# A change to a kernel

A Trainium2 kernel in raw Bass. Each change is traced through the code before it is run; then its result is given, and at the end why.

## The inputs

From the reference program:

~~~python
kernel_name = 'mk_gps_d1_gnn_r8_a27c6f'
~~~

The reference program's inputs, by name, type and shape:

~~~text
x: float32 [12500, 256]
src: int32 [212500]
dst: int32 [212500]
edge_weight: float32 [212500]
L0_gnn_W1: float32 [256, 256]
L0_gnn_b1: float32 [256]
L0_gnn_W2: float32 [256, 256]
L0_gnn_b2: float32 [256]
L0_mix_Wq: float32 [256, 256]
L0_mix_Wk: float32 [256, 256]
L0_mix_Wv: float32 [256, 256]
L0_mix_Wm: float32 [256, 256]
L0_mix_W1: float32 [512, 512]
L0_mix_W2: float32 [512, 256]
L0_mix_g1: float32 [256]
L0_mix_b1: float32 [256]
L0_mix_g2: float32 [256]
L0_mix_b2: float32 [256]
L0_ffn_gate_w: float32 [256, 8]
L0_ffn_gate_b: float32 [8]
L0_ffn_w1: float32 [8, 256, 1024]
L0_ffn_b1: float32 [8, 1024]
L0_ffn_w2: float32 [8, 1024, 256]
L0_ffn_b2: float32 [8, 256]
~~~

## The kernel

This version passes the check below. Parts that the changes do not touch are left out, as marked.

~~~python
import concourse.bass as bass
from concourse import mybir
from contextlib import ExitStack
import numpy as np
F32 = mybir.dt.float32
I32 = mybir.dt.int32
U8 = mybir.dt.uint8
ALU = mybir.AluOpType
ACT = mybir.ActivationFunctionType
AX = mybir.AxisListType
P = 128
N = 12500
D = 256
KD = D // P
# ... lines 15 to 18 left out
BANKS = TURN // SUB
SLOTS = GROUP * TURN
TURNS = -(-E // (P * SLOTS))
NCH = TURNS * SLOTS
NT = TURNS
NP = NT * P
WIN = 64
# ... lines 26 to 31 left out
BANK = 512
KVS = P + 1
F1 = 512
NE = 8
F = 1024
FC = F // P
CAP = -(-5 * N // (4 * NE))
# ... lines 39 to 50 stand in the diff
SPARE = UNITS * P
AGG = SPARE + WIN
TABLES = "natural_log_exp_and_others"
# ... lines 54 to 61 stand in the diff
def semaphores(nc, ctx, suffix=""):
    taken = []
    def sem(name):
        taken.append(nc.alloc_semaphore(name=f"{name}{suffix}"))
        return taken[-1]
    def clear():
        nc.clear_and_free_semaphores(taken)
        nc.all_engine_barrier()
    ctx.callback(clear)
    return sem
# ... lines 72 to 74 left out
    return nc.values_load_multi_w_load_instructions(of, engines=(engine,), min_val=0, max_val=most)[1]
def two_by_two(engine, loops, body, peeled=1):
# ... lines 77 to 84 left out
def prepare(nc, m):
    with ExitStack() as ctx:
        def sb(name, shape, dt):
            return ctx.enter_context(nc.sbuf_tensor(name, shape, dt))
        sem = semaphores(nc, ctx)
        rows = sb("ln_rows", [P, PSLOTS, PB, D], F32)
# ... lines 91 to 115 left out
        x_loaded = [sem(f"x_loaded{s}") for s in range(PSLOTS)]
# ... lines 117 to 121 left out
        xn_stored = [sem(f"xn_stored{s}") for s in range(PSLOTS)]
# ... lines 123 to 135 left out
        loops = n_blocks // PSLOTS
# ... lines 137 to 149 left out
        with nc.Block("prepare") as block:
            @block.sync
            def _(sp):
                sp.dma_start(dst_rows[:, :, :],
                             m.in_dst_rows.rearrange("t (g e) -> t g e", g=TURN)).then_inc(edges_loaded, 16)
                sp.dma_start(dst_i[:, :], m.in_dst).then_inc(edges_loaded, 16)
                for s in range(PSLOTS):
                    sp.dma_start(rows[:, s, :, :], x_blocks[s]).then_inc(x_loaded[s], 16)
                with sp.Fori(1, loops) as i:
                    for s in range(PSLOTS):
                        sp.wait_ge(xn_done, i * PSLOTS + (s + 1 - PSLOTS))
                        sp.dma_start(rows[:, s, :, :],
                                     x_blocks[bass.ds(i * PSLOTS + s, 1)].rearrange("b p j f -> (b p) j f")
                                     ).then_inc(x_loaded[s], 16)
                for to, of in consts:
                    sp.dma_start(to, of).then_inc(consts_loaded, 16)
                sp.wait_ge(consts_loaded, 16 * len(consts))
            @block.scalar
            def _(act):
# ... lines 169 to 173 left out
                with act.Fori(0, loops) as i:
                    for s in range(PSLOTS):
                        act.wait_ge(mv_done, i * PSLOTS + s + 1)
                        nc.scalar.activation(sd[:, s, :], mv[:, s, :, 1], ACT.Sqrt,
                                             bias=m.eps[:, 0:1]).then_inc(sd_done, 1)
# ... lines 179 to 187 left out
            def _(pool):
# ... lines 189 to 194 left out
                nc.gpsimd.affine_select(out=m.ident[:, :], in_=m.zeros[:, 0:P], compare_op=ALU.not_equal, fill=1.0,
                                        base=0, pattern=[[-1, P]], channel_multiplier=1).then_inc(iotas_done, 1)
                nc.gpsimd.affine_select(out=m.upto[:, :], in_=m.ones[:, :], compare_op=ALU.is_ge, fill=0.0,
                                        base=0, pattern=[[1, P]], channel_multiplier=-1).then_inc(iotas_done, 1)
# ... lines 199 to 210 left out
            def _(dve):
# ... lines 212 to 276 left out
                nc.vector.tensor_tensor_scan(more_sum[:, :], more_one[:, :], more_f[:, :], 0.0,
                                             ALU.mult, ALU.add).then_inc(tables_done, 1)
# ... lines 279 to 285 left out
                nc.vector.tensor_scalar(m.ln1_gh[:, :], m.ln1_gh[:, :], -0.5, None, ALU.mult).then_inc(tables_done, 1)
                nc.vector.tensor_scalar(m.ln2_gh[:, :], m.ln2_gh[:, :], -0.5, None, ALU.mult).then_inc(tables_done, 1)
                nc.vector.tensor_scalar(m.ln2_b[:, :], m.ln2_b[:, :], -1.0, None, ALU.add).then_inc(tables_done, 1)
                wait_apart(dve, early_ready, 2, m.passed)
                dve.wait_ge(tables_done, 15)
def gather(nc, m, layer, source, mixer, denser):
    with ExitStack() as ctx:
        def sb(name, shape, dt=F32):
            return ctx.enter_context(nc.sbuf_tensor(f"{name}{layer}", shape, dt))
        sem = semaphores(nc, ctx, layer)
# ... lines 296 to 303 left out
        rows = sb("rows", [P, 2, SLOTS, D])
# ... lines 305 to 310 left out
        rows_loaded = [[sem(f"rows_loaded{u}{b}_") for b in range(BANKS)] for u in range(2)]
# ... lines 312 to 324 left out
        loops = TURNS // 2
# ... lines 326 to 342 left out
        with nc.Block(f"gather{layer}") as block:
            @block.sync
            def _(sp):
# ... lines 346 to 350 left out
                def turn(i, u):
                    sp.wait_ge(rows_loaded[u][BANKS - 1], 16 * GROUP * SUB * i)
# ... lines 353 to 364 left out
                mix.load_past(sp)
                for u in range(2):
# ... lines 367 to 373 stand in the diff
                    for u in range(2):
                        pool.wait_ge(idx_loaded[u], 16 * i + 16)
                        wait_apart(pool, rows_used[u], i + 1, m.pool_passed)
                        for k in range(SLOTS):
                            nc.gpsimd.indirect_dma_start(
                                out=rows[:, u, k, :], out_offset=None, in_=source,
                                in_offset=bass.IndirectOffsetOnAxis(ap=idx[:, u, k:k + 1], axis=0)
                            ).then_inc(rows_loaded[u][k // (GROUP * SUB)], 16)
            @block.vector
            def _(dve):
                def take(t, u):
                    nc.vector.tensor_copy(rel_now[:, u, :], m.dst_rel[:, bass.ds(t * SLOTS, SLOTS)]
                                          ).then_inc(rel_ready, 1)
                    nc.vector.tensor_copy(wgt_now[:, u, :], m.wgt[:, bass.ds(t * SLOTS, SLOTS)]
                                          ).then_inc(rel_ready, 1)
                    dve.wait_ge(rel_ready, 2 * t + 2)
                    selection(u).then_inc(sel_ready, 1)
# ... lines 391 to 395 left out
                def turn(i, u):
# ... lines 397 to 399 left out
                    if not before_first(i, u, 1):
                        dve.wait_ge(summed, t)
                        dve.sem_inc(m.passed, 1)
# ... lines 403 to 409 left out
                    wait_apart(dve, summed, t + 1, m.passed)
# ... lines 411 to 414 left out
                    wait_apart(dve, added, t * TURN + TURN, m.passed)
                    with dve.If(first < end):
                        with dve.Fori(first, end) as w:
                            nc.vector.tensor_scalar(rel_now[:, u, :], rel_now[:, u, :], float(-WIN), None,
                                                    ALU.add).then_inc(further_step, 1)
# ... lines 420 to 422 left out
                            for g in range(TURN):
                                at = low[g] + (w - first + 1) * WIN
                                inside = at <= SPARE
                                at = dve.snap(inside * at + (1 - inside) * SPARE).with_bounds(min_val=0, max_val=SPARE)
                                add_window(g, at).then_inc(further_step, 1)
                                wait_apart(dve, further_step, further_steps * w + g + 2, m.passed)
                    dve.sem_inc(turn_added, 1)
# ... lines 430 to 434 left out
            def _(act):
                mix.act_begin(act)
                def turn(i, u):
                    dense.act(act, i, u, 0, turn_added)
                    mix.act(act, i, u, 0)
                    dense.act(act, i, u, 1, turn_added)
                    mix.act(act, i, u, 1)
                    dense.act(act, i, u, 2, turn_added)
                    mix.act(act, i, u, 2)
                two_by_two(act, loops, turn, dense.peeled)
                mix.act_end(act)
                dense.act_end(act, turn_added)
            @block.tensor
            def _(pe):
                pe.sem_inc(rows_used[0], 1)
                mix.pe_begin(pe)
                dense.pe_begin(pe)
                def turn(i, u):
# ... lines 453 to 455 left out
                    if not before_first(i, u, 1):
                        wait_apart(pe, turn_added, t, m.pe_passed)
                    wait_apart(pe, sel_ready, t + 1, m.pe_passed)
                    for g in range(TURN):
                        if g % SUB == 0:
                            pe.wait_ge(rows_loaded[u][g // SUB], 16 * GROUP * SUB * (i + 1))
# ... lines 462 to 478 left out
def dense_first(nc, m, sb, sem, ps, shared):
# ... lines 480 to 488 left out
    weights_loaded = sem("g1_weights_loaded")
# ... lines 490 to 504 left out
    def take(dve, j, u):
        dve.wait_ge(z_ready, 2 * j + (u + 1))
        nc.vector.tensor_tensor(pre[:, :], z, b_g1[:, :], ALU.add).then_inc(pre_ready, 1)
# ... lines 508 to 540 left out
        first, end = left(sp)
# ... lines 542 to 556 left out
        first, end = left(pe)
# ... lines 558 to 576 left out
        first, end = left(dve)
# ... lines 578 to 594 left out
        first, end = left(act)
# ... lines 596 to 601 left out
    dense.load_weights, dense.sp, dense.sp_end = load_weights, sp, sp_end
# ... lines 603 to 606 left out
def keys_values(nc, m, sb, sem, ps, shared):
# ... lines 608 to 616 left out
    turned = ps("kv_turned", KD, P)
    proj = [ps(f"kv_proj{n}_", 1, D) for n in range(2)]
    total = ps("kv_total", KD, KVS)
    weights_loaded = sem("kv_weights_loaded")
# ... lines 621 to 632 left out
    def load(sp, t, u):
        sp.dma_start(tile[:, u, :], m.xn[bass.ds(t * P, P), :]).then_inc(tile_loaded[u], 16)
    def load_weights(sp):
        for to, of in ((w_k, m.in_w_k), (w_v, m.in_w_v)):
            sp.dma_start(to[:, :, :], of.rearrange("(k p) n -> p k n", p=P)).then_inc(weights_loaded, 16)
    def free(sp, i, u):
        sp.wait_ge(tile_turned, 2 * i + (u + 1))
    def pe_begin(pe):
        pe.wait_ge(weights_loaded, 32)
# ... lines 642 to 664 left out
    def dve(dve, i, u, place):
# ... lines 666 to 669 left out
        if place == 2:
            dve.wait_ge(k_exp_ready, t + 1)
            nc.vector.scalar_tensor_tensor(keys[:, :], proj[0][:, 0, :], 0.0, k_exp[:, :],
                                           ALU.max, ALU.add).then_inc(keys_ready, 1)
    def act(act, i, u, place):
# ... lines 675 to 683 stand in the diff
        nc.scalar.copy(values[:, :, 0:P], proj[1][:, 0, :].rearrange("p (k n) -> p k n", k=KD)).then_inc(values_ready, 1)
        nc.scalar.copy(values[:, :, P:KVS],
                       m.valid[:, bass.ds(t, 1)].rearrange("p (o n) -> p o n", o=1).to_broadcast([P, KD, 1])
# ... lines 687 to 692 left out
            def _(dve):
                dve.wait_ge(total_done, 1)
                nc.vector.memset(m.kv[:, :, :], 0.0).then_inc(kv_zeroed, 1)
                dve.wait_ge(kv_zeroed, 1)
                for j in range(HC):
                    head = slice(j * HD, (j + 1) * HD)
                    nc.vector.tensor_scalar(m.kv[head, :, head], total[head, :, head], 1.0 / N, None, ALU.mult)
                    nc.vector.tensor_copy(m.kv[head, :, P + j:P + j + 1], total[head, :, P:KVS]).then_inc(kv_done, 1)
                dve.wait_ge(kv_done, HC)
    mix.load, mix.free, mix.pe_begin, mix.pe, mix.pe_end = load, free, pe_begin, pe, pe_end
    mix.dve, mix.act, mix.after = dve, act, after
# ... lines 704 to 707 left out
def attend(nc, m, sb, sem, ps, shared):
# ... lines 709 to 718 left out
    hidden = sb("hidden", [P, F1 // P, P])
    scaled = sb("scaled", [P, D])
    result = sb("result", [P, 2, D])
# ... lines 722 to 733 left out
    hidden_ps = ps("hidden_ps", F1 // P, P)
# ... lines 735 to 764 left out
    def load(sp, t, u):
        sp.dma_start(tile[:, u, :], m.xn[bass.ds(t * P, P), :]).then_inc(tile_loaded[u], 16)
# ... lines 767 to 937 left out
    mix.load, mix.free, mix.store, mix.stored = load, free, store, all_stored
# ... lines 939 to 942 left out
    mix.after = lambda: None
    return mix
def dense_second(nc, m, sb, sem, ps, shared):
# ... lines 946 to 954 left out
    xf = sb("xf_rows", [P, 2, D])
# ... lines 956 to 964 left out
    weights_loaded = sem("g2_weights_loaded")
# ... lines 966 to 1026 left out
    def take(dve, j, u):
        dve.wait_ge(z_ready, count(j, u) + 1)
        nc.vector.tensor_tensor(pre[:, :], z[:, 0, :], b_g2[:, :], ALU.add).then_inc(pre_ready, 1)
# ... lines 1030 to 1067 left out
    def load(sp, j, u, n, fresh):
        if not fresh:
            sp.wait_ge(x2_ready, count(j, u) - 1)
        sp.dma_start(x_in[:, u, :], m.x[bass.ds(n * P, P), :]).then_inc(x_loaded[u], 16)
        sp.dma_start(mix_in[:, u, :], m.mix[bass.ds(n * P, P), :]).then_inc(mix_loaded[u], 16)
# ... lines 1073 to 1090 left out
        after = pair(j + 1, u, 1)
# ... lines 1092 to 1105 left out
        first, end = left(sp)
# ... lines 1107 to 1114 left out
    def pe_begin(pe):
        pe.wait_ge(weights_loaded, 32)
        pe.sem_inc(m.pe_passed, 1)
    def pe_step(pe, j, u, c):
        if c is None or 3 <= c < UNITS + 3:
            gate_products(pe, *pair(j, u, 3), c == 3)
        if c is None or 2 <= c < UNITS + 2:
            if c is None or c >= 3:
                wait_apart(pe, pre_ready, count(j, u) if c is None or c < UNITS else UNITS, m.pe_passed)
            turn_rows(pe, *pair(j, u, 2))
        elif c == 1:
            wait_apart(pe, pre_ready, 1, m.pe_passed)
# ... lines 1127 to 1136 left out
        first, end = left(pe)
# ... lines 1138 to 1143 left out
    def dve_begin(dve):
        nc.vector.memset(m.logits[:, UNITS:NT, :], 0.0)
        dve.wait_ge(weights_loaded, 32)
        dve.sem_inc(m.passed, 1)
# ... lines 1148 to 1165 left out
        first, end = left(dve)
# ... lines 1167 to 1193 left out
        first, end = left(act)
# ... lines 1195 to 1201 left out
    dense.peeled = LAG // 2 + 2
    dense.load_weights, dense.sp, dense.sp_end = load_weights, sp, sp_end
    dense.pe_begin, dense.pe, dense.pe_end = pe_begin, pe, pe_end
# ... lines 1205 to 1210 stand in the diff
            return ctx.enter_context(nc.sbuf_tensor(name, shape, dt))
        sem = semaphores(nc, ctx)
        def ps(name):
            bank = ctx.enter_context(nc.psum_tensor(name, [P, BANK], F32))
            return bank[:, 0:HALF * NE].rearrange("p (j e) -> p j e", e=NE)
        HALF = NT // 2
# ... lines 1217 to 1223 stand in the diff
        counts = sb("counts", [P, NT, NE])
        ends = sb("ends", [P, NT, NE])
        nth = sb("nth", [P, NT])
        expert_row = sb("expert_row", [P, NT])
        kept = sb("kept", [P, NT])
        row = sb("row", [P, NT])
        one = sb("route_one", [P, NT])
        left_i = sb("left_i", [P, NE], I32)
        left_f = sb("left_f", [P, NE])
        spare_i = sb("spare_i", [P, NT], I32)
        spare_f = sb("spare_f", [P, NT])
        blocks_i = sb("blocks_i", [1, NE], I32)
        blocks_f = sb("blocks_f", [1, NE])
# ... lines 1237 to 1242 stand in the diff
        chosen_ready = sem("chosen_ready")
        counted = sem("counted")
        step = sem("route_step")
        def by_tile(of):
            return of.rearrange("p (j o) -> p j o", o=1).to_broadcast([P, NT, NE])
        def by_expert(of):
            return of.rearrange("p (o e) -> p o e", o=1).to_broadcast([P, NT, NE])
        with nc.Block("route") as block:
            @block.gpsimd
# ... lines 1252 to 1261 stand in the diff
                for k in range(2):
# ... lines 1263 to 1268 stand in the diff
                def link(instruction):
                    count[0] += 1
                    instruction.then_inc(step, 1)
                    dve.wait_ge(step, count[0])
# ... lines 1273 to 1281 stand in the diff
                link(nc.vector.reciprocal(total[:, :], total[:, :]))
                link(nc.vector.tensor_tensor(probs[:, :, :], probs[:, :, :], by_tile(total[:, :]), ALU.mult))
                link(nc.vector.tensor_reduce(top[:, :], probs[:, :, :], AX.X, ALU.max))
# ... lines 1285 to 1289 left out
                nc.vector.tensor_tensor(chosen[:, :, :], chosen[:, :, :], by_tile(m.valid[:, :]),
                                        ALU.mult).then_inc(chosen_ready, 1)
# ... lines 1292 to 1308 left out
                nc.vector.tensor_scalar(kept[:, :], nth[:, :], float(CAP), None, ALU.is_le)
                link(nc.vector.tensor_tensor(row[:, :], expert_row[:, :], nth[:, :], ALU.add))
                link(nc.vector.tensor_tensor(kept[:, :], kept[:, :], m.valid[:, :], ALU.mult))
# ... lines 1312 to 1319 stand in the diff
                link(nc.vector.tensor_scalar(blocks_f[:, :], blocks_i[:, :], 1.0, None, ALU.max))
                link(nc.vector.tensor_tensor_scan(blocks_end[:, :], one[0:1, 0:NE], blocks_f[:, :], 0.0,
# ... lines 1322 to 1376 stand in the diff
            return ctx.enter_context(nc.sbuf_tensor(name, shape, dt))
        sem = semaphores(nc, ctx)
# ... lines 1379 to 1389 stand in the diff
        scaled = sb("y_scaled", [P, TT, D])
        result = sb("y_result", [P, TT, D])
        x2 = sb("x2_of_tokens", [P, TT, D])
        finite = sb("finite", [P, TT, D], U8)
# ... lines 1394 to 1410 stand in the diff
        hidden_done = sem("e_hidden_done")
        by_act = sem("hidden_by_act")
# ... lines 1413 to 1423 stand in the diff
        out_free = sem("out_free")
        setup = sem("experts_setup")
# ... lines 1426 to 1434 stand in the diff
            with engine.Fori(first, end) as n:
                body(e, u, ii, n, first)
            return end
        def each(engine, body):
            with engine.Fori(0, NE // 2) as ii:
                for u in range(2):
                    blocks_of(engine, ii, u, body)
# ... lines 1442 to 1459 stand in the diff
                            in_offset=bass.IndirectOffsetOnAxis(ap=target_i[:, tt:tt + 1], axis=0)
                        ).then_inc(x2_gathered, 16)
                    wait_apart(pool, result_ready, n + 1, m.pool_passed)
                    for tt in range(TT):
                        nc.gpsimd.indirect_dma_start(
                            out=m.out, out_offset=bass.IndirectOffsetOnAxis(ap=target_i[:, tt:tt + 1], axis=0),
# ... lines 1466 to 1516 stand in the diff
                    pe.wait_ge(y_taken, n * TT + TT)
                    for tt in range(TT):
                        for f in range(FC):
                            if tt == 0 and f in (0, FC - 2):
# ... lines 1521 to 1527 stand in the diff
                turn(0)
                each(pe, block_of)
            @block.scalar
            def _(act):
                def copy(n):
                    act.wait_ge(turned, n + 2)
                    nc.scalar.copy(tokens_t[:, :, :], turn_ps[:, :, :]).then_inc(tokens_t_ready, 1)
# ... lines 1535 to 1541 stand in the diff
                each(act, block_of)
# ... lines 1543 to 1548 stand in the diff
                    nc.vector.tensor_scalar(finite[:, :, :], scaled[:, :, :], 0.0, 0.0, ALU.mult, ALU.is_equal)
                    nc.vector.tensor_tensor(nan[:, :, :], scaled[:, :, :], scaled[:, :, :],
                                            ALU.not_equal).then_inc(masks, 1)
                    wait_apart(dve, masks, 3 * n + 1, m.passed)
                    nc.vector.copy_predicated(now, finite[:, :, :], scaled[:, :, :]).then_inc(masks, 1)
                    wait_apart(dve, masks, 3 * n + 2, m.passed)
# ... lines 1555 to 1597 stand in the diff
def program(nc, ins, out, scratch):
    m = Memory()
    (m.x, m.in_src, m.in_dst, m.in_dst_rows, m.in_wgt, m.in_w_g1, m.in_b_g1, m.in_w_g2, m.in_b_g2,
     m.in_w_q, m.in_w_k, m.in_w_v, m.in_w_m, m.in_w_1, m.in_w_2, m.in_ln1_g, m.in_ln1_b, m.in_ln2_g, m.in_ln2_b,
     m.in_gate_w, m.in_gate_b, m.w_e1, m.in_b_e1, m.w_e2, m.in_b_e2) = ins
    m.out = out
    m.xn = scratch("xn", [NP + P, D], F32)
# ... lines 1605 to 1611 stand in the diff
    with ExitStack() as ctx:
        def sb(name, shape, dt=F32):
            return ctx.enter_context(nc.sbuf_tensor(name, shape, dt))
        m.passed = ctx.enter_context(nc.semaphore("passed"))
        m.pool_passed = ctx.enter_context(nc.semaphore("pool_passed"))
# ... lines 1617 to 1623 stand in the diff
        m.again = sb("again", [1, 2], I32)
        m.cols = sb("cols", [P, WIN])
# ... lines 1626 to 1629 left out
        m.zeros = sb("zeros", [P, KD * KVS])
# ... lines 1631 to 1644 left out
        prepare(nc, m)
        with ExitStack() as agg_ctx:
# ... lines 1647 to 1657 stand in the diff
           L0_ffn_w1, L0_ffn_b1, L0_ffn_w2, L0_ffn_b2):
    import concourse.bacc as bacc
# ... lines 1660 to 1685 left out
    def scratch(name, shape, dt):
        return nc.dram_tensor(name, shape, dt, kind=SCRATCH_KIND).ap()
    program(nc, ins, out, scratch)
    return run(nc, [arrays], core_ids=[0]).results[0]["out"][:N]
SCRATCH_KIND = "Internal"
~~~

## The check

Each version is built for the chip and then run in the instruction-level simulator with its race detector on. The run must end, and the outputs must be finite and agree with the reference within bounds. A version can fail by a data race, a semaphore race, a deadlock, NaN or inf, wrong values, a read of memory that it has not written, or a refusal by the build. The simulator fills memory that was never written with NaN and refuses most reads of bytes that still belong to an earlier tile.

## Change 1, to the kernel above

~~~diff
--- before.py
+++ after.py
@@ -39,12 +39,10 @@
 ROWS = -(-CAP // P) * P
 TB = 256
 TRASH = NE * ROWS
-XW = D + 2
-ZERO = -(-(TRASH // P) // TURNS)
+GROUPS = TRASH // P
+HOT = 4
 PB = 2
 PSLOTS = 4
-ST = 2
-SETS = 7
 PAIR = 2
 LAG = 8
 UNITS = 2 * -(-N // (2 * P))
@@ -54,8 +52,9 @@
 LOG_WIN = 6
 LOG_TB = 8
 LOG_SPARE = 3
-assert 1 << LOG_WIN == WIN and 1 << LOG_TB == TB and NP >= N and TURNS % 2 == 0 and NT % (PB * PSLOTS) == 0
-assert UNITS % (SETS * ST) == 0 and UNITS % 2 == 0 and LAG % 2 == 0 and UNITS > TURNS - LAG
+LOG_P = 7
+assert 1 << LOG_WIN == WIN and 1 << LOG_TB == TB and 1 << LOG_P == P and GROUPS == P and NP >= N and TURNS % 2 == 0 and NT % (PB * PSLOTS) == 0
+assert UNITS % 2 == 0 and LAG % 2 == 0 and UNITS > TURNS - LAG
 def wait_apart(engine, semaphore, value, passed):
     engine.wait_ge(semaphore, value)
     engine.sem_inc(passed, 1)
@@ -367,7 +366,6 @@
                     dense.sp(sp, loops - 1, u)
                 mix.stored(sp)
                 dense.sp_end(sp)
-                sp.wait_ge(m.xe_zeroed, 16 * TURNS)
             @block.gpsimd
             def _(pool):
                 with pool.Fori(0, loops) as i:
@@ -675,9 +673,6 @@
         t = 2 * i + u
         if place:
             return
-        act.dma_start(m.xe[bass.ds(t * (ZERO * P), ZERO * P), :].rearrange("(p n) f -> p n f", p=P),
-                      m.zeros[:, 0:XW].rearrange("p (o f) -> p o f", o=1).to_broadcast([P, ZERO, XW])
-                      ).then_inc(m.xe_zeroed, 16)
         act.wait_ge(tile_turned, t + 1)
         nc.scalar.copy(xt[:, :, :], turned[:, :, :]).then_inc(xt_ready, 1)
         act.wait_ge(projected, t + 1)
@@ -1205,6 +1200,12 @@
     dense.dve_begin, dense.dve, dense.dve_end = dve_begin, dve, dve_end
     dense.act, dense.act_end = act, act_end
     return dense
+def load_expert(sp, m, e, u):
+    one = slice(e, e + 1) if isinstance(e, int) else bass.ds(e, 1)
+    sp.dma_start(m.w1[u][:, :, :], m.w_e1[one].rearrange("o (k p) f -> p (o k) f", p=P)).then_inc(m.weights_loaded[u], 16)
+    sp.dma_start(m.w2[u][:, :, :], m.w_e2[one].rearrange("o (k p) f -> p (o k) f", p=P)).then_inc(m.weights_loaded[u], 16)
+    sp.dma_start(m.b1[u][:, :], m.in_b_e1[:, one, :].rearrange("p o f -> p (o f)")).then_inc(m.weights_loaded[u], 16)
+    sp.dma_start(m.b2[u][:, :], m.in_b_e2[one, :].to_broadcast([P, D])).then_inc(m.weights_loaded[u], 16)
 def route(nc, m):
     with ExitStack() as ctx:
         def sb(name, shape, dt=F32):
@@ -1217,7 +1218,21 @@
         probs = sb("probs", [P, NT, NE])
         most = sb("most", [P, NT])
         total = sb("total", [P, NT])
-        top = m.prob
+        top = sb("prob", [P, NT])
+        minus_top = sb("minus_prob", [P, NT])
+        token = sb("token", [P, NT])
+        row_i = sb("row_i", [P, NT], I32)
+        hi_i = sb("row_group_i", [P, NT], I32)
+        hi = sb("row_group", [P, NT])
+        lo = sb("row_in_group", [P, NT])
+        place_i = sb("place_i", [P, P], I32)
+        place = sb("place", [P, P])
+        lo_hot = sb("lo_hot", [P, HOT, P])
+        hi_hot = sb("hi_hot", [P, HOT, 2, P])
+        away = sb("away", [P, HOT, P])
+        spare_row = sb("spare_row_f", [P, GROUPS])
+        empty = sb("empty_slot", [P, GROUPS])
+        slot_f = sb("slot_f", [P, GROUPS])
         marked = sb("marked", [P, NT, NE])
         first = sb("first", [P, NT])
         chosen = sb("chosen", [P, NT, NE])
@@ -1237,6 +1252,13 @@
         blocks_end = sb("blocks_end", [1, NE])
         nth_ps = [ps(f"nth_ps{k}") for k in range(2)]
         count_ps = [ps(f"count_ps{k}") for k in range(2)]
+        slot_ps = ctx.enter_context(nc.psum_tensor("slot_ps", [P, BANK], F32))[:, 0:2 * P].rearrange(
+            "p (k n) -> p k n", k=2)
+        rows_ready = sem("route_rows")
+        away_ready = sem("away_ready")
+        token_hot = sem("token_hot")
+        prob_hot = sem("prob_hot")
+        slots_added = sem("slots_added")
         iotas = sem("route_iotas")
         shifted = sem("route_shifted")
         exps_ready = sem("route_exps")
@@ -1252,10 +1274,29 @@
             def _(pool):
                 nc.gpsimd.iota(left_i[:, :], [[-1, NE]], base=NE, channel_multiplier=0).then_inc(iotas, 1)
                 nc.gpsimd.iota(spare_i[:, :], [[P, NT]], base=TRASH, channel_multiplier=1).then_inc(iotas, 1)
+                nc.gpsimd.iota(place_i[:, :], [[1, P]], base=0, channel_multiplier=0).then_inc(iotas, 1)
+                nc.gpsimd.iota(m.spare_i[:, :], [[0, GROUPS]], base=0, channel_multiplier=1).then_inc(iotas, 1)
+            @block.sync
+            def _(sp):
+                for u in range(2):
+                    load_expert(sp, m, u, u)
             @block.scalar
             def _(act):
                 act.wait_ge(shifted, 1)
                 nc.scalar.activation(probs[:, :, :], m.logits[:, :, :], ACT.Exp).then_inc(exps_ready, 1)
+                def distance(j):
+                    nc.scalar.activation(away[:, j % HOT, :], place[:, :], ACT.Abs, bias=hi[:, j:j + 1], scale=-1.0
+                                         ).then_inc(away_ready, 1)
+                act.wait_ge(rows_ready, 1)
+                distance(0)
+                for j in range(UNITS):
+                    if j + 1 < UNITS:
+                        distance(j + 1)
+                    if j >= HOT:
+                        act.wait_ge(slots_added, j + 1 - HOT)
+                    wait_apart(act, away_ready, j + 1, m.act_passed)
+                    nc.scalar.activation(hi_hot[:, j % HOT, 1, :], away[:, j % HOT, :], ACT.Relu,
+                                         bias=top[:, j:j + 1], scale=minus_top[:, j:j + 1]).then_inc(prob_hot, 1)
             @block.tensor
             def _(pe):
                 pe.wait_ge(chosen_ready, 1)
@@ -1263,6 +1304,11 @@
                     half = chosen[:, k * HALF:(k + 1) * HALF, :]
                     nc.tensor.matmul(nth_ps[k], m.upto[:, :], half, start=True, stop=True)
                     nc.tensor.matmul(count_ps[k], m.ones[:, :], half, start=True, stop=True).then_inc(counted, 1)
+                for j in range(UNITS):
+                    pe.wait_ge(token_hot, j + 1)
+                    wait_apart(pe, prob_hot, j + 1, m.pe_passed)
+                    nc.tensor.matmul(slot_ps[:, :, :], lo_hot[:, j % HOT, :], hi_hot[:, j % HOT, :, :], start=(j == 0),
+                                     stop=(j == UNITS - 1)).then_inc(slots_added, 1)
             @block.vector
             def _(dve):
                 count = [0]
@@ -1273,9 +1319,13 @@
                 link(nc.vector.tensor_reduce(most[:, :], m.logits[:, :, :], AX.X, ALU.max))
                 nc.vector.tensor_tensor(m.logits[:, :, :], m.logits[:, :, :], by_tile(most[:, :]),
                                         ALU.subtract).then_inc(shifted, 1)
-                dve.wait_ge(iotas, 2)
+                dve.wait_ge(iotas, 4)
                 nc.vector.tensor_copy(left_f[:, :], left_i[:, :])
                 nc.vector.tensor_copy(spare_f[:, :], spare_i[:, :])
+                nc.vector.tensor_copy(place[:, :], place_i[:, :])
+                link(nc.vector.tensor_scalar(m.spare_i[:, :], m.spare_i[:, :], LOG_SPARE, None, ALU.arith_shift_right))
+                link(nc.vector.tensor_scalar(spare_row[:, :], m.spare_i[:, :], float(N + 1), None, ALU.add))
+                nc.vector.tensor_scalar(m.spare_i[:, :], spare_row[:, :], -1.0, None, ALU.add)
                 link(nc.vector.memset(one[:, :], 1.0))
                 dve.wait_ge(exps_ready, 1)
                 link(nc.vector.tensor_reduce(total[:, :], probs[:, :, :], AX.X, ALU.add))
@@ -1312,8 +1362,20 @@
                 link(nc.vector.scalar_tensor_tensor(row[:, :], row[:, :], -1.0, spare_f[:, :],
                                                     ALU.add, ALU.subtract))
                 link(nc.vector.tensor_tensor(row[:, :], row[:, :], kept[:, :], ALU.mult))
-                nc.vector.tensor_tensor(m.row[:, :], row[:, :], spare_f[:, :], ALU.add)
-                nc.vector.tensor_scalar(m.token[:, :], spare_f[:, :], float(1 - TRASH), None, ALU.add)
+                link(nc.vector.tensor_tensor(row[:, :], row[:, :], spare_f[:, :], ALU.add))
+                nc.vector.tensor_scalar(token[:, :], spare_f[:, :], float(1 - TRASH), None, ALU.add)
+                nc.vector.tensor_scalar(minus_top[:, :], top[:, :], -1.0, None, ALU.mult)
+                link(nc.vector.tensor_copy(row_i[:, :], row[:, :]))
+                link(nc.vector.tensor_scalar(hi_i[:, :], row_i[:, :], LOG_P, None, ALU.arith_shift_right))
+                nc.vector.tensor_copy(hi[:, :], hi_i[:, :]).then_inc(rows_ready, 1)
+                dve.wait_ge(rows_ready, 1)
+                link(nc.vector.scalar_tensor_tensor(lo[:, :], hi[:, :], float(-P), row[:, :], ALU.mult, ALU.add))
+                for j in range(UNITS):
+                    if j >= HOT:
+                        dve.wait_ge(slots_added, j + 1 - HOT)
+                    nc.vector.tensor_scalar(lo_hot[:, j % HOT, :], place[:, :], lo[:, j:j + 1], None, ALU.is_equal)
+                    nc.vector.tensor_scalar(hi_hot[:, j % HOT, 0, :], place[:, :], hi[:, j:j + 1], token[:, j:j + 1],
+                                            ALU.is_equal, ALU.mult).then_inc(token_hot, 1)
                 link(nc.vector.tensor_scalar(blocks_i[:, :], ends[0:1, NT - 1, :], float(CAP), float(TB - 1),
                                              ALU.min, ALU.add))
                 link(nc.vector.tensor_scalar(blocks_i[:, :], blocks_i[:, :], LOG_TB, None, ALU.arith_shift_right))
@@ -1322,55 +1384,13 @@
                                                   ALU.mult, ALU.add))
                 nc.vector.tensor_copy(m.blocks[0:1, :, 1], blocks_end[:, :])
                 link(nc.vector.tensor_tensor(m.blocks[0:1, :, 0], blocks_end[:, :], blocks_f[:, :], ALU.subtract))
-def scatter(nc, m):
-    with ExitStack() as ctx:
-        def sb(name, shape, dt=F32):
-            return ctx.enter_context(nc.sbuf_tensor(name, shape, dt))
-        sem = semaphores(nc, ctx)
-        rows = sb("s_rows", [P, SETS, ST, XW])
-        row_now = sb("row_now", [P, SETS, ST], I32)
-        rows_loaded = [sem(f"s_rows_loaded{u}") for u in range(SETS)]
-        row_ready = [sem(f"s_row_ready{u}") for u in range(SETS)]
-        scattered = [sem(f"scattered{u}") for u in range(SETS)]
-        loops = UNITS // (SETS * ST)
-        xf_blocks = m.xf.rearrange("(b j p) f -> b p j f", p=P, j=ST)
-        with nc.Block("scatter") as block:
-            @block.sync
-            def _(sp):
-                for u in range(SETS):
-                    sp.dma_start(rows[:, u, :, 0:D], xf_blocks[u]).then_inc(rows_loaded[u], 16)
-                with sp.Fori(1, loops) as i:
-                    for u in range(SETS):
-                        sp.wait_ge(scattered[u], 16 * ST * i)
-                        sp.dma_start(rows[:, u, :, 0:D],
-                                     xf_blocks[bass.ds(SETS * i + u, 1)].rearrange("b p j f -> (b p) j f")
-                                     ).then_inc(rows_loaded[u], 16)
-            @block.vector
-            def _(dve):
-                def take(b, u):
-                    nc.vector.tensor_copy(rows[:, u, :, D], m.token[:, bass.ds(b * ST, ST)])
-                    nc.vector.tensor_copy(rows[:, u, :, D + 1], m.prob[:, bass.ds(b * ST, ST)])
-                    nc.vector.tensor_copy(row_now[:, u, :], m.row[:, bass.ds(b * ST, ST)]).then_inc(row_ready[u], 1)
-                for u in range(SETS):
-                    take(u, u)
-                with dve.Fori(1, loops) as i:
-                    for u in range(SETS):
-                        wait_apart(dve, scattered[u], 16 * ST * i, m.passed)
-                        take(SETS * i + u, u)
-            @block.gpsimd
-            def _(pool):
-                with pool.Fori(0, loops) as i:
-                    for u in range(SETS):
-                        pool.wait_ge(row_ready[u], i + 1)
-                        pool.sem_inc(m.pool_passed, 1)
-                        wait_apart(pool, rows_loaded[u], 16 * i + 16, m.pool_passed)
-                        for j in range(ST):
-                            nc.gpsimd.indirect_dma_start(
-                                out=m.xe, out_offset=bass.IndirectOffsetOnAxis(ap=row_now[:, u, j:j + 1], axis=0),
-                                in_=rows[:, u, j, :], in_offset=None).then_inc(scattered[u], 16)
-                for u in range(SETS):
-                    pool.wait_ge(scattered[u], 16 * ST * loops)
-                    pool.sem_inc(m.pool_passed, 1)
+                dve.wait_ge(slots_added, UNITS)
+                link(nc.vector.scalar_tensor_tensor(empty[:, :], slot_ps[:, 0, :], 0.0, spare_row[:, :],
+                                                    ALU.is_equal, ALU.mult))
+                link(nc.vector.scalar_tensor_tensor(slot_f[:, :], slot_ps[:, 0, :], -1.0, empty[:, :],
+                                                    ALU.add, ALU.add))
+                nc.vector.tensor_copy(m.slot_i[:, :], slot_f[:, :])
+                link(nc.vector.tensor_copy(m.slot_prob[:, :], slot_ps[:, 1, :]))
 def experts(nc, m):
     with ExitStack() as ctx:
         def sb(name, shape, dt=F32):
@@ -1379,11 +1399,7 @@
         def ps(name, n):
             return ctx.enter_context(nc.psum_tensor(name, [P, BANK], F32))[:, 0:n]
         TT = TB // P
-        w1 = [sb(f"w1_{u}", [P, KD, F]) for u in range(2)]
-        w2 = [sb(f"w2_{u}", [P, FC, D]) for u in range(2)]
-        b1 = [sb(f"b1_{u}", [P, FC]) for u in range(2)]
-        b2 = [sb(f"b2_{u}", [P, D]) for u in range(2)]
-        tokens = sb("tokens", [P, TT, XW])
+        tokens = sb("tokens", [P, TT, D])
         tokens_t = sb("tokens_t", [P, KD, TB])
         hidden = sb("e_hidden", [P, FC, TB])
         y = sb("y", [P, TT, D])
@@ -1394,17 +1410,14 @@
         nan = sb("nan", [P, TT, D], U8)
         zeros = sb("y_zeros", [P, TT, D])
         prob = sb("prob_now", [P, TT])
-        none = sb("no_token", [P, TT])
-        target = sb("target", [P, TT])
+        fetch_i = sb("fetch_i", [P, TT], I32)
+        next_i = sb("next_i", [P, TT], I32)
         target_i = sb("target_i", [P, TT], I32)
-        spare_i = sb("spare_row_i", [P, TT], I32)
-        spare_f = sb("spare_row_f", [P, TT])
         turn_ps = ps("e_turn_ps", KD * TB).rearrange("p (k n) -> p k n", k=KD)
         HB = 4
         hidden_ps = [ps(f"e_hidden_ps{f}", TB) for f in range(HB)]
         y_ps = [ps(f"y_ps{tt}", D) for tt in range(TT)]
-        assert N + (TB >> LOG_SPARE) <= UNITS * P
-        weights_loaded = [sem(f"weights_loaded{u}") for u in range(2)]
+        assert N + (P >> LOG_SPARE) <= UNITS * P
         tokens_loaded = sem("tokens_loaded")
         turned = sem("e_turned")
         tokens_t_ready = sem("tokens_t_ready")
@@ -1413,11 +1426,10 @@
         by_dve = sem("hidden_by_dve")
         y_done = sem("y_done")
         y_taken = sem("y_taken")
-        ids_step = sem("ids_step")
-        ids_taken = sem("ids_taken")
-        target_ready = sem("target_ready")
+        indices = sem("indices_moved")
         x2_gathered = sem("x2_gathered")
         y_scaled = sem("y_scaled_ready")
+        prob_ready = sem("prob_ready")
         masks = sem("masks")
         result_ready = sem("result_ready")
         out_scattered = sem("out_scattered")
@@ -1426,9 +1438,9 @@
         def bounds(engine, e):
             return [engine.value_load(m.blocks[0:1, bass.ds(e, 1), k], min_val=0, max_val=NE * ROWS // TB)
                     for k in range(2)]
-        def rows_of(of, e, n, first):
-            at = (e * ROWS + (n - first) * TB).with_bounds(min_val=0, max_val=(NE * ROWS - TB))
-            return of[bass.ds(at, TB), :].rearrange("(j p) f -> p j f", p=P)
+        def slots_of(of, e, n, first):
+            at = (e * (ROWS // P) + (n - first) * TT).with_bounds(min_val=0, max_val=GROUPS - TT)
+            return of[:, bass.ds(at, TT)]
         def blocks_of(engine, ii, u, body):
             e = 2 * ii + u
             first, end = bounds(engine, e)
@@ -1442,18 +1454,18 @@
         with nc.Block("experts") as block:
             @block.gpsimd
             def _(pool):
-                def load(e, u):
-                    one = bass.ds(e, 1)
-                    pool.dma_start(w1[u][:, :, :], m.w_e1[one].rearrange("o (k p) f -> p (o k) f", p=P)
-                                   ).then_inc(weights_loaded[u], 16)
-                    pool.dma_start(w2[u][:, :, :], m.w_e2[one].rearrange("o (k p) f -> p (o k) f", p=P)
-                                   ).then_inc(weights_loaded[u], 16)
-                    pool.dma_start(b1[u][:, :], m.in_b_e1[:, one, :].rearrange("p o f -> p (o f)")
-                                   ).then_inc(weights_loaded[u], 16)
-                    pool.dma_start(b2[u][:, :], m.in_b_e2[one, :].to_broadcast([P, D])
-                                   ).then_inc(weights_loaded[u], 16)
+                def pass_on(n):
+                    nc.gpsimd.tensor_copy(target_i[:, :], next_i[:, :]).then_inc(indices, 1)
+                    wait_apart(pool, indices, 3 * n + 1, m.pool_passed)
+                    nc.gpsimd.tensor_copy(next_i[:, :], fetch_i[:, :]).then_inc(indices, 1)
+                    wait_apart(pool, indices, 3 * n + 2, m.pool_passed)
+                def fetch():
+                    for tt in range(TT):
+                        nc.gpsimd.indirect_dma_start(
+                            out=tokens[:, tt, :], out_offset=None, in_=m.xf,
+                            in_offset=bass.IndirectOffsetOnAxis(ap=fetch_i[:, tt:tt + 1], axis=0)
+                        ).then_inc(tokens_loaded, 16)
                 def move(n):
-                    wait_apart(pool, target_ready, n + 1, m.pool_passed)
                     for tt in range(TT):
                         nc.gpsimd.indirect_dma_start(
                             out=x2[:, tt, :], out_offset=None, in_=m.x2,
@@ -1466,51 +1478,54 @@
                             in_=result[:, tt, :], in_offset=None).then_inc(out_scattered, 16)
                     pool.wait_ge(out_scattered, (n + 1) * (16 * TT))
                     pool.sem_inc(out_free, 1)
-                for u in range(2):
-                    load(u, u)
-                nc.gpsimd.iota(spare_i[:, :], [[P, TT]], base=0, channel_multiplier=1).then_inc(setup, 1)
+                def block_of(e, u, ii, n, first):
+                    wait_apart(pool, turned, n + 1, m.pool_passed)
+                    pass_on(n)
+                    nc.gpsimd.tensor_copy(fetch_i[:, :], slots_of(m.slot_i, e, n, first)).then_inc(indices, 1)
+                    wait_apart(pool, indices, 3 * n + 3, m.pool_passed)
+                    fetch()
+                    move(n)
+                nc.gpsimd.tensor_copy(fetch_i[:, :], m.spare_i[:, 0:TT]).then_inc(setup, 1)
+                nc.gpsimd.tensor_copy(next_i[:, :], m.spare_i[:, 0:TT]).then_inc(setup, 1)
                 nc.gpsimd.memset(zeros[:, :, :], 0.0).then_inc(setup, 1)
-                pool.sem_inc(out_free, 1)
-                def move_all(ii, u):
-                    return blocks_of(pool, ii, u, lambda e, u, ii, n, first: move(n))
-                with pool.Fori(0, NE // 2 - 1) as ii:
+                pool.wait_ge(setup, 3)
+                pool.sem_inc(m.pool_passed, 1)
+                with pool.Fori(0, NE // 2) as ii:
                     for u in range(2):
-                        end = move_all(ii, u)
-                        wait_apart(pool, target_ready, end + 1, m.pool_passed)
-                        load(2 * ii + (2 + u), u)
-                for u in range(2):
-                    end = move_all(NE // 2 - 1, u)
+                        blocks_of(pool, ii, u, block_of)
+                first, end = bounds(pool, NE - 1)
+                wait_apart(pool, turned, end + 1, m.pool_passed)
+                pass_on(end)
+                nc.gpsimd.tensor_copy(fetch_i[:, :], m.spare_i[:, 0:TT]).then_inc(indices, 1)
+                wait_apart(pool, indices, 3 * end + 3, m.pool_passed)
+                fetch()
                 move(end)
+                pass_on(end + 1)
+                move(end + 1)
             @block.sync
             def _(sp):
-                def load(e, u, ii, n, first):
-                    sp.wait_ge(turned, n + 1)
-                    wait_apart(sp, ids_taken, n + 1, m.sp_passed)
-                    sp.dma_start(tokens[:, :, :], rows_of(m.xe, e, n, first)).then_inc(tokens_loaded, 16)
-                each(sp, load)
-                first, end = bounds(sp, NE - 1)
-                sp.wait_ge(turned, end + 1)
-                sp.wait_ge(ids_taken, end + 1)
-                sp.dma_start(tokens[:, :, :], m.xe[0:TB, :].rearrange("(j p) f -> p j f", p=P)
-                             ).then_inc(tokens_loaded, 16)
-                wait_apart(sp, out_free, end + 2, m.sp_passed)
+                with sp.Fori(0, NE // 2 - 1) as ii:
+                    for u in range(2):
+                        first, end = bounds(sp, 2 * ii + u)
+                        wait_apart(sp, y_scaled, (end + 1) * TT, m.sp_passed)
+                        load_expert(sp, m, 2 * ii + (2 + u), u)
             @block.tensor
             def _(pe):
                 def turn(n):
-                    pe.wait_ge(tokens_loaded, 16 * n + 16)
+                    pe.wait_ge(tokens_loaded, (n + 1) * (16 * TT))
                     for j in range(TT):
                         for h in range(KD):
                             last = nc.tensor.transpose(turn_ps[:, h, j * P:(j + 1) * P],
                                                        tokens[:, j, h * P:(h + 1) * P], m.ident[:, :])
                     last.then_inc(turned, 1)
                 def block_of(e, u, ii, n, first):
-                    pe.wait_ge(weights_loaded[u], 64 * ii + 64)
+                    pe.wait_ge(m.weights_loaded[u], 64 * ii + 64)
                     pe.wait_ge(tokens_t_ready, n + 1)
                     for f in range(FC):
                         if f >= HB:
                             pe.wait_ge(by_dve if f % 2 else by_act, n * (FC // 2) + ((f - HB) // 2 + 1))
                         for k in range(KD):
-                            last = nc.tensor.matmul(hidden_ps[f % HB], w1[u][:, k, f * P:(f + 1) * P],
+                            last = nc.tensor.matmul(hidden_ps[f % HB], m.w1[u][:, k, f * P:(f + 1) * P],
                                                     tokens_t[:, k, :], start=(k == 0), stop=(k == KD - 1))
                         last.then_inc(hidden_done, 1)
                     turn(n + 1)
@@ -1521,7 +1536,7 @@
                                 have = (n * (FC // 2)) + (FC // 2 - 1 if f == 0 else FC // 2)
                                 pe.wait_ge(by_act, have)
                                 pe.wait_ge(by_dve, have)
-                            last = nc.tensor.matmul(y_ps[tt], hidden[:, f, tt * P:(tt + 1) * P], w2[u][:, f, :],
+                            last = nc.tensor.matmul(y_ps[tt], hidden[:, f, tt * P:(tt + 1) * P], m.w2[u][:, f, :],
                                                     start=(f == 0), stop=(f == FC - 1))
                         last.then_inc(y_done, 1)
                 pe.sem_inc(turned, 1)
@@ -1535,7 +1550,7 @@
                 def block_of(e, u, ii, n, first):
                     for f in range(0, FC, 2):
                         act.wait_ge(hidden_done, n * FC + (f + 1))
-                        nc.scalar.activation(hidden[:, f, :], hidden_ps[f % HB], ACT.Relu, bias=b1[u][:, f:f + 1]
+                        nc.scalar.activation(hidden[:, f, :], hidden_ps[f % HB], ACT.Relu, bias=m.b1[u][:, f:f + 1]
                                              ).then_inc(by_act, 1)
                     copy(n + 1)
                 copy(0)
@@ -1543,6 +1558,7 @@
             @block.vector
             def _(dve):
                 def finish(n):
+                    wait_apart(dve, out_free, n + 1, m.passed)
                     wait_apart(dve, y_scaled, (n + 1) * TT, m.passed)
                     now = result[:, :, :]
                     nc.vector.tensor_scalar(now, scaled[:, :, :], -1e4, 1e4, ALU.max, ALU.min)
@@ -1555,43 +1571,30 @@
                     nc.vector.copy_predicated(now, nan[:, :, :], zeros[:, :, :]).then_inc(masks, 1)
                     dve.wait_ge(masks, 3 * n + 3)
                     dve.sem_inc(m.passed, 1)
-                    dve.wait_ge(x2_gathered, 16 * TT * (n + 1))
+                    dve.wait_ge(x2_gathered, 16 * TT * (n + 2))
                     nc.vector.tensor_tensor(now, now, x2[:, :, :], ALU.add).then_inc(result_ready, 1)
                 def block_of(e, u, ii, n, first):
-                    wait_apart(dve, tokens_loaded, 16 * n + 16, m.passed)
                     wait_apart(dve, y_scaled, (n + 1) * TT, m.passed)
-                    nc.vector.scalar_tensor_tensor(none[:, :], tokens[:, :, D], 0.0, spare_f[:, :],
-                                                   ALU.is_equal, ALU.mult).then_inc(ids_step, 1)
-                    nc.vector.tensor_copy(prob[:, :], tokens[:, :, D + 1])
-                    dve.wait_ge(ids_step, n + 1)
-                    nc.vector.scalar_tensor_tensor(target[:, :], tokens[:, :, D], -1.0, none[:, :],
-                                                   ALU.add, ALU.add).then_inc(ids_taken, 1)
+                    nc.vector.tensor_copy(prob[:, :], slots_of(m.slot_prob, e, n, first)).then_inc(prob_ready, 1)
                     for f in range(1, FC, 2):
                         dve.wait_ge(hidden_done, n * FC + (f + 1))
-                        nc.vector.tensor_scalar(hidden[:, f, :], hidden_ps[f % HB], b1[u][:, f:f + 1], 0.0,
+                        nc.vector.tensor_scalar(hidden[:, f, :], hidden_ps[f % HB], m.b1[u][:, f:f + 1], 0.0,
                                                 ALU.add, ALU.max).then_inc(by_dve, 1)
                     finish(n)
                     for tt in range(TT):
                         dve.wait_ge(y_done, n * TT + (tt + 1))
-                        nc.vector.tensor_tensor(y[:, tt, :], y_ps[tt], b2[u][:, :], ALU.add).then_inc(y_taken, 1)
+                        nc.vector.tensor_tensor(y[:, tt, :], y_ps[tt], m.b2[u][:, :], ALU.add).then_inc(y_taken, 1)
+                    wait_apart(dve, prob_ready, n + 1, m.passed)
                     for tt in range(TT):
                         dve.wait_ge(y_taken, (n + 1) * TT + (tt + 1))
                         last = nc.vector.tensor_scalar(scaled[:, tt, :], y[:, tt, :], prob[:, tt:tt + 1], None,
                                                        ALU.mult)
                         last.then_inc(y_scaled, 1)
-                    wait_apart(dve, out_free, n + 2, m.passed)
-                    wait_apart(dve, ids_taken, n + 2, m.passed)
-                    nc.vector.tensor_copy(target_i[:, :], target[:, :]).then_inc(target_ready, 1)
                 dve.sem_inc(y_taken, TT)
-                dve.sem_inc(ids_taken, 1)
-                dve.wait_ge(setup, 2)
-                nc.vector.tensor_scalar(spare_i[:, :], spare_i[:, :], LOG_SPARE, None,
-                                        ALU.arith_shift_right).then_inc(setup, 1)
                 dve.wait_ge(setup, 3)
-                nc.vector.tensor_scalar(spare_f[:, :], spare_i[:, :], float(N + 1), None, ALU.add).then_inc(setup, 1)
+                dve.sem_inc(m.passed, 1)
                 nc.vector.memset(scaled[:, :, :], 0.0).then_inc(y_scaled, TT)
-                dve.wait_ge(setup, 4)
-                nc.vector.tensor_scalar(target_i[:, :], spare_f[:, :], -1.0, None, ALU.add).then_inc(target_ready, 1)
+                nc.vector.memset(result[:, :, :], 0.0).then_inc(result_ready, 1)
                 each(dve, block_of)
                 first, end = bounds(dve, NE - 1)
                 finish(end)
@@ -1605,7 +1608,6 @@
     m.h1 = scratch("h1", [UNITS * P, D], F32)
     m.mix = scratch("mix", [NP, D], F32)
     m.x2 = scratch("x2", [UNITS * P, D], F32)
-    m.xe = scratch("xe", [TRASH + NP, XW], F32)
     m.xf = scratch("xf", [UNITS * P, D], F32)
     m.low_dram = scratch("low_dram", [TURNS, TURN], I32)
     m.more_dram = scratch("more_dram", [TURNS, 2], I32)
@@ -1617,7 +1619,7 @@
         m.pe_passed = ctx.enter_context(nc.semaphore("pe_passed"))
         m.sp_passed = ctx.enter_context(nc.semaphore("sp_passed"))
         m.act_passed = ctx.enter_context(nc.semaphore("act_passed"))
-        m.xe_zeroed = ctx.enter_context(nc.semaphore("xe_zeroed"))
+        m.weights_loaded = [ctx.enter_context(nc.semaphore(f"weights_loaded{u}")) for u in range(2)]
         m.wgt = sb("wgt", [P, NCH + SLOTS])
         m.dst_rel = sb("dst_rel", [P, NCH + SLOTS])
         m.table = sb("table", [1, TURNS, TURN + 2], I32)
@@ -1647,11 +1649,14 @@
             m.agg = agg_ctx.enter_context(nc.sbuf_tensor("agg", [P, KD, AGG], F32))
             gather(nc, m, 1, m.xn, keys_values, dense_first)
             gather(nc, m, 2, m.h1, attend, dense_second)
-        m.row = sb("row_of", [P, NT], I32)
-        m.token = sb("token", [P, NT])
-        m.prob = sb("prob", [P, NT])
+        m.w1 = [sb(f"w1_{u}", [P, KD, F]) for u in range(2)]
+        m.w2 = [sb(f"w2_{u}", [P, FC, D]) for u in range(2)]
+        m.b1 = [sb(f"b1_{u}", [P, FC]) for u in range(2)]
+        m.b2 = [sb(f"b2_{u}", [P, D]) for u in range(2)]
+        m.slot_i = sb("slot_token", [P, GROUPS], I32)
+        m.slot_prob = sb("slot_prob", [P, GROUPS])
+        m.spare_i = sb("spare_row_i", [P, GROUPS], I32)
         route(nc, m)
-        scatter(nc, m)
         experts(nc, m)
 def kernel(x, src, dst, edge_weight, L0_gnn_W1, L0_gnn_b1, L0_gnn_W2, L0_gnn_b2, L0_mix_Wq, L0_mix_Wk, L0_mix_Wv,
            L0_mix_Wm, L0_mix_W1, L0_mix_W2, L0_mix_g1, L0_mix_b1, L0_mix_g2, L0_mix_b2, L0_ffn_gate_w, L0_ffn_gate_b,
~~~

### Trace

1. Hunks in order.
   - Constants: XW, ZERO, ST and SETS go; GROUPS, HOT=4 and LOG_P=7 come.
   - Gather and keys_values: the zeroing DMA of `m.xe` and its wait go.
   - `load_expert`: four SP DMAs on `m.weights_loaded[u]`.
   - `route`: new tiles, bank `slot_ps`, semaphores `rows_ready`, `away_ready`, `token_hot`, `prob_hot`, `slots_added`; two more iotas; ACT, PE and DVE loops over UNITS.
   - `scatter`: removed.
   - `experts`: tokens gathered by index from `m.xf`; `fetch_i`, `next_i`, `target_i` pipeline on Pool; weights reloaded by SP; `result` zeroed at the start.
   - `program`: weights and slot tables now live across route and experts.

2. Numbers. CAP = ceil(62500/32) = 1954, ROWS = 2048, TRASH = 16384, GROUPS = 128 = P, UNITS = 98, UNITS·P = 12544. The highest spare row is 12500 + (127>>3) = 12515, inside 12544. The assertion N + 16 <= 12544 holds.

3. Index arithmetic in route. A kept token has row 0..16383, so `hi` = row>>7 is 0..127 and `lo` = row − 128·hi. An unkept one has row TRASH + 128j + p, so `hi` >= 128 and matches no `place`. The matmul gives slot[lo, k, hi] as the sum over tokens of lo_hot·hi_hot. For k = 0 that is 128j + p + 1. On ACT, Relu(top − top·|place − hi|) gives top at distance 0 and at most 0 elsewhere. An empty slot gives 0 − 1 + N + 1 + (p>>3). A filled one gives the token number. Values agree with the removed scheme.

4. Route rings.
   - DVE at j = 4 waits `slots_added` >= 1, so matmul 0 has left `lo_hot[0]`; at j = 97 it waits 94, so matmul 93 is done.
   - ACT waits the same before its half of `hi_hot`. PE waits `token_hot` and `prob_hot` >= j+1.
   - Does `distance(j + 1)` overwrite `away` while Relu j−3 reads it? Step j−1 waited `away_ready` >= j, which includes distance j−1, issued after Relu j−3 on the strict FIFO of ACT. That closes it.
   - No circle: ACT needs only `rows_ready`, its own steps and older matmuls.

5. Operands and PSUM. Five route banks are named: two nth, two count, one slot. `slot_ps` uses 2·128 fp32 = 1 KiB of its bank, with `start=(j == 0)` only. Each DVE read takes one PSUM input. Abs and Relu are, by the Trainium skill on ScalarE tables, filler functions in every set. Pool touches only SBUF. DVE waits `iotas` >= 4 before `place_i` and `m.spare_i`; the later rewrites of `m.spare_i` go through `link`.

6. Weights. Route's SP loads experts 0 and 1: 4·16 = 64 on each semaphore, which belongs to the outer context and is not cleared by route. SP waits `y_scaled` >= (end+1)·TT; the count is 2 from the memset plus 2 per block, so all blocks of that expert are finished, with w1, w2, b1 and b2 read. PE waits 64·ii + 64. Blocks per expert are at least one by `ALU.max` 1.0. Agreement on every trip.

7. Slots. `at` reaches 7·16 + 7·2 = 126 = GROUPS − TT, in bounds. `prob` is written after `y_scaled` (n+1)·TT and read after `prob_ready` n+1.

8. Pool trips. Start: fetch = next = spare, setup 3.
   - n = 0: `turned` >= 1 comes from `pe.sem_inc`; target = spare, next = spare, fetch = block 0; `indices` 1, 2, 3.
   - n = 1: target = spare, next = block 0, fetch = block 1.
   - n = 2: target = block 0.
   - `result_ready` is 1 by memset, 2 by finish(0) on zeros, 3 by finish(1) on block 0. So move(2) pairs with block 0.
   - Tail: `indices` 3·end+3, then pass_on(end+1) and move(end+1), paired with finish(end). Correct pairing.

9. Deadlock question. finish(n) waits `out_free` n+1 from move(n) and `x2_gathered` 32(n+2) from move(n+1)'s gather. Pool reaches that gather after `turned` n+2, from turn(n), which PE performs during block n−1. move(n) needs only finish(n−1). At the end the tail issues move(end) after `turned` >= end+1, from turn(end−1). No circle.

10. `tokens` and `fetch_i`: pool block n+1 waits `turned` n+2, so turn(n) has waited `tokens_loaded` 32(n+1). Both the gather's write and its index read are finished.

11. `x2` and `target_i`: who waits for the gather of move(0)? In general, move(n) waits `result_ready` n+1, raised by finish(n−1), which waited `x2_gathered` >= 32(n+1); so gather n is complete before block n+1. For n = 0 the increment comes from `nc.vector.memset(result[:, :, :], 0.0).then_inc(result_ready, 1)`, which waits on no gather. The first wait on `x2_gathered` is 32·2 = 64 in finish(0), which needs gather 1 already issued.

12. Between gather 0 and gather 1 on Pool: `wait_apart(pool, result_ready, 1)` is met by the memset; `pool.wait_ge(out_scattered, 32)` covers only the scatters; `turned` >= 2 covers only fetch 0, issued before gather 0. Then pass_on(1) rewrites `target_i`, and gather 1 writes `x2[:, tt, :]`, the same bytes as gather 0. No semaphore orders the two writes.

13. Does the shared Pool queue order them? The Trainium skill on DMA says that a later completion shows earlier descriptors finished reading, not writing, on one engine's queue, and that nothing orders DMAs across the 16 engines. So the scatter's completion does not prove that gather 0 has landed. The removed code had no such hole: result_ready 1 came from finish(0), after `x2_gathered` >= 32. Both early gathers fetch the same spare rows, so the bytes would match and values would survive; an overlap check would still object.

14. Is same-queue order accepted elsewhere? SP waits only `rows_loaded[u][BANKS - 1]` in the printed part of the gather, which hints that a last DMA may stand for earlier ones' index reads; the neighbouring lines are left out, so this does not settle writes.

15. Weighing. Arithmetic, rings, waits and bounds hold. The one open place is the pair of unawaited writes to `x2` from move(0) and move(1), met on the first trips of every run. A checker crediting queue order would let the version pass; by the stated ordering rules the two writes are unordered. The forecast is a data race on `x2`, with a pass as the main alternative.

Verdict before the run: it fails with a data race (chance of passing: 45 in 100).

### Result

The version failed with a data race.

~~~text
RaceCondition: Single-core race (core 0)
WRITE(out) without proper synchronization with prior op WRITE(out) that updates out_scattered to 16, but this WRITE only waited on out_scattered >= 0 since its last clear or decrement (208 increments before that are not counted). Both are SDMA packets (numbered per (queue, engine) ring, over the whole run, in the order their producers registered them): prior is packets on SWDGE queue 0 (qPoolDynamic) engines 0,1 (#3337 on engine 0); current is packets on SWDGE queue 0 (qPoolDynamic) engines 0,1 (#3338 on engine 0): the two DMAs spray these bytes over their engines differently (or the simulator [cut]
Prior Instruction I-15765 :  PL DMACopy out=[dt.float32@out_set:[[256, 12544], [1, 256]]] in=[dt.float32@y_result_set:[[512, 128], [1, 256]], dt.int32@target_i_set:[[2, 128], [1, 1]], R[Pool_last_index_15763]] queue=qPoolDynamic mode=Copy oob_is_err=True cce_op=AluOpType.bypass single_packet=False ant_dge_precooked=False  update:S[out_scattered]+=16
Current Instruction I-15768 :  PL DMACopy out=[dt.float32@out_set:[[256, 12544], [1, 256]]] in=[dt.float32@y_result_set+256:[[512, 128], [1, 256]], dt.int32@target_i_set+1:[[2, 128], [1, 1]], R[Pool_last_index_15766]] queue=qPoolDynamic mode=Copy oob_is_err=True cce_op=AluOpType.bypass single_packet=False ant_dge_precooked=False  update:S[out_scattered]+=16
~~~

## Trying a fix

The trace missed this fault. The prior write, which brings `out_scattered` to 16, scatters `result[:, 0, :]`; the current one, `result[:, 1, :]` of the same move, waited only for 0. The message's end is cut. In move(0) both index columns come from `m.spare_i[:, 0:TT]`. The added iota `[[0, GROUPS]]` gives every column p, hence row 12500 + (p>>3) twice; the removed `[[P, TT]]` gave the second column 16 other rows. Empty slots repeat the slip through `spare_row`. The repair must separate the two columns of every block: `slots_of` starts at an even column, so column parity suffices, and fixing the iota cures both uses without serialising the scatters. Steps 11 and 12 found a further unordered pair, gathers 0 and 1 into `x2`; DVE can await gather 0 before `result_ready` 1.

~~~diff
--- before.py
+++ after.py
@@ -1276,5 +1276,6 @@
                 nc.gpsimd.iota(spare_i[:, :], [[P, NT]], base=TRASH, channel_multiplier=1).then_inc(iotas, 1)
                 nc.gpsimd.iota(place_i[:, :], [[1, P]], base=0, channel_multiplier=0).then_inc(iotas, 1)
-                nc.gpsimd.iota(m.spare_i[:, :], [[0, GROUPS]], base=0, channel_multiplier=1).then_inc(iotas, 1)
+                nc.gpsimd.iota(m.spare_i[:, :].rearrange("p (a j) -> p a j", j=TB // P),
+                               [[0, GROUPS * P // TB], [P, TB // P]], base=0, channel_multiplier=1).then_inc(iotas, 1)
             @block.sync
             def _(sp):
@@ -1418,5 +1419,5 @@
         hidden_ps = [ps(f"e_hidden_ps{f}", TB) for f in range(HB)]
         y_ps = [ps(f"y_ps{tt}", D) for tt in range(TT)]
-        assert N + (P >> LOG_SPARE) <= UNITS * P
+        assert N + (TB >> LOG_SPARE) <= UNITS * P
         tokens_loaded = sem("tokens_loaded")
         turned = sem("e_turned")
@@ -1595,4 +1596,5 @@
                 dve.sem_inc(m.passed, 1)
                 nc.vector.memset(scaled[:, :, :], 0.0).then_inc(y_scaled, TT)
+                dve.wait_ge(x2_gathered, 16 * TT)
                 nc.vector.memset(result[:, :, :], 0.0).then_inc(result_ready, 1)
                 each(dve, block_of)
~~~

Even columns now name rows 12500 to 12515 and odd ones 12516 to 12531, below 12544, so the two scatters of a move share no row. The new DVE wait orders gather 0 before gather 1 and makes no circle: Pool issues gather 0 after the first `turned`, needing nothing further from DVE. The risks are the two-dimensional iota pattern, which no printed line uses, and another race later in the experts loop. A pass is likely. Chance of passing: 80 in 100.

The patched version passed the check.

The pass confirms that the patched version races nowhere in the check; it was not run on a chip. Parting the rows cures the fault and keeps the change. "a further unordered pair, gathers 0 and 1 into `x2`" is false: `pool.wait_ge(out_scattered, ...)` already orders gather 1 after gather 0. The added DVE wait is thus extra order, holding the first scatters until gather 0 lands.

## Why change 1 failed

Two DMAs that write the same bytes need proper synchronization between them, whatever they write: that is the rule of the message. The line `pool.wait_ge(out_scattered, ...)` stands after both scatters of a move, so before the change disjoint rows alone kept them safe.

On a chip the order is open too: the Trainium skill's DMA page orders nothing across the 16 engines. But the raced rows are all >= N and `[:N]` drops them, so only the checker objects (not run).

The trace in hindsight. The forecast was right. Its cause was wrong: the trace blamed `x2`, the message names `m.out`. Step 2 computed 12515 yet did not compare the two columns.

Step 3, "Values agree with the removed scheme", is false: tt = 1 had 12516 to 12531.

Step 12, "No semaphore orders the two writes", and step 13, "does not prove that gather 0 has landed", are false. Each completion increment lands after every earlier write of its engine, across queues, and on SWDGE all 16 engines post it. The wait for `out_scattered` 32 therefore covers gather 0.

Step 12's "covers only the scatters" falls with them; step 13's "an overlap check would still object" rests on the same mistake.

Step 15, "The one open place", is false. So are its "the two writes are unordered" and its "Arithmetic, rings, waits and bounds hold": two scatters with no wait between them hit the same rows. Step 5, "the later rewrites of `m.spare_i` go through `link`", is false of the last one, which is a plain call; the next `link` is on the memset after it. Step 14 rested on left-out lines.

To carry over. When a change rebuilds the indices of indirect scatters, list the destination rows of every two scatters with no wait between them, padding included; a checker for races compares bytes even where the rows are thrown away.
